# A change to a kernel

A Trainium2 kernel in raw Bass. Each change is traced through the code before it is run; then its result is given, and at the end why.

## The inputs

From the reference program:

~~~python
kernel_name = 'mk_conv_preact_d2_conv_nchw256_0dce19'
~~~

The reference program's inputs, by name, type and shape:

~~~text
x: float32 [16, 256, 64, 64]
L0_conv_W_qkv: float32 [384, 256]
L0_conv_W_out: float32 [256, 128]
L0_conv_b_out: float32 [256]
L0_conv_g_norm: float32 [256]
L0_conv_g_out: float32 [256]
L1_conv_w_qkv: float32 [768, 256]
L1_conv_w_dw: float32 [768, 1, 5, 5]
L1_conv_w_pw: float32 [96, 8, 8]
L1_conv_w_proj: float32 [256, 512]
L1_conv_bn_gamma: float32 [256]
L1_conv_bn_beta: float32 [256]
L1_conv_bn_mean: float32 [256]
L1_conv_bn_var: float32 [256]
~~~

## The kernel

This version passes the check below. Parts that the changes do not touch are left out, as marked.

~~~python
from contextlib import ExitStack
import math
import numpy as np
import concourse.bass as bass
from concourse import mybir
F32, F16 = mybir.dt.float32, mybir.dt.float16
ALU, ACT = mybir.AluOpType, mybir.ActivationFunctionType
AX = mybir.AxisListType.X
RMAX = bass.bass_isa.ReduceOp.max
IMAGES, CH, H, W = 16, 256, 64, 64
N = H * W
P = 128
KT = CH // P
C = 512
NC = N // C
HALF = N // 2
TP = 124
DU = 9
HEADS0, D0 = 4, 32
HID = HEADS0 * D0
D1 = 8
PAIRS = 2
QUADS = 4
TY = 3
TAPS = 5
RB = 4
NH = 4
NB = H // RB
WP = W + TAPS - 1
GCOL = TAPS * D1 * RB
CONVS = QUADS * TY
SLOTS = CONVS + 2 * TY
WS = 1024.0
XS0, XS1 = 1024.0, 64.0
PROJ = 1.0 / (WS * XS1)
CI, CONE, CG8, CM32, CM8, CMGT, CTS, CSEL = (128 * j for j in range(8))
CSC = CSEL + 32
E_RMS, E_DEN, E_GN, L_XS0, L_RMS, CNUM = range(6)
# ... lines 39 to 52 left out
def bc(ap, shape):
    return ap.broadcast_to(shape)
def two_layers(nc, x, cst, w0t, vecs, woutt, w1t, pwp, dwp, wpd, wpa, out):
    ctx = ExitStack()
    with ctx:
        def sb(name, shape, dt=F32):
            return ctx.enter_context(nc.sbuf_tensor(name, shape, dt))
        def sem(name):
            return ctx.enter_context(nc.semaphore(name))
        w1_d = nc.dram_tensor("w1_split", (PAIRS, P, 2 * KT * TY * P), F16, kind="Internal").ap()
        wc_d = nc.dram_tensor("wc_split", (PAIRS * CONVS, P, 4 * 2 * GCOL), F16, kind="Internal").ap()
        X = sb("X", [P, KT, N])
        XN = sb("XN", [P, NC, 2, KT, C], F16)
        QKV = sb("QKV", [P, TY, 2, RB, NB + 1, WP], F16)
        CT = sb("CT", [P, 2, 4, NB * WP], F16)
        CW = sb("CW", [P, 2, 4, 2, TAPS, 32], F16)
        OK = sb("OK", [P, 2 * C])
        OV = sb("OV", [P, 2 * C])
        OQ = sb("OQ", [P, 2, 2 * C])
        QA = sb("QA", [P, RB, 2 * C])
        KTb = sb("KTb", [P, 2, 4, P])
        VTb = sb("VTb", [P, 2, 4, P + 1])
        DN = sb("DN", [P, 2, C])
        W0 = sb("W0", [P, 2, KT, 3 * HID], F16)
        W1 = sb("W1", [P, 2, KT, TY, P], F16)
        WOUT = sb("WOUT", [P, CH])
        WPD = sb("WPD", [P, PAIRS, CH])
        WPA = sb("WPA", [P, 2, CH])
        CO = sb("CO", [P, CSC + CNUM])
        I16 = sb("I16", [P, P], F16)
        PD = sb("PD", [P, CH])
        PA = sb("PA", [P, CH])
        KVM = sb("KVM", [P, P])
        KVS = sb("KVS", [P, P])
        DM = sb("DM", [P, P])
        DMD = sb("DMD", [P, P])
        KS = sb("KS", [P, 2])
        ST = sb("ST", [P, KT, NC, 6])
        MV = sb("MV", [P, KT, 2])
        G4 = sb("G4", [P, 4, 2])
        RS = sb("RS", [P, KT])
        NBI = sb("NBI", [P, KT])
        VEC = sb("VEC", [P, 10, KT])
        MX = sb("MX", [P, 3, 4])
        KSC = sb("KSC", [P, 1])
        SCA = sb("SCA", [P, 1])
        KMX = sb("KMX", [P, NC])
        KB = sb("KB", [P, 2])
        SK = sb("SK", [P, 4])
        QX = sb("QX", [P, 2, 4, HEADS0])
        QSM = sb("QSM", [P, 2, 4, HEADS0])
        QR = sb("QR", [P, 2, 4, HEADS0])
        flat = QKV[:, :, :, :, :, :].rearrange("p a b c d e -> p (a b c d e)").bitcast(F32)
        KBUF, QS, VT = (flat[:, j * N:(j + 1) * N] for j in range(3))
        EKT = KTb
        ctf = CT[:, :, :, :].rearrange("p a b c -> p (a b c)").bitcast(F32)
        HB = ctf[:, 0:NH * KT * C].rearrange("p (s k n) -> p s k n", s=NH, k=KT)
        qaf = QA[:, :, :].rearrange("p a b -> p (a b)")
        SQ = OQ[:, :, :].rearrange("p s (k n) -> p s k n", k=KT)
        SQS = qaf[:, 2 * C:4 * C].rearrange("p (s n) -> p s n", s=2)
        INV = qaf[:, 4 * C:6 * C].rearrange("p (s n) -> p s n", s=2)
        QM = qaf[:, 6 * C:8 * C].rearrange("p (s n) -> p s n", s=2)
        MM = OV[:, 0:CH]
        SM = OV[:, CH:CH + P]
        QF = OK[:, :].rearrange("p (s n) -> p s n", s=2)
        QN = OV[:, :].rearrange("p (s n) -> p s n", s=2)
        xf = XN[:, :, :, :, :].rearrange("p c a k n -> p (c a k n)")
        nw = KT * TY * 2 * P
        W0F = xf.bitcast(F32)[:, 0:KT * 3 * HID].rearrange("p (k n) -> p k n", k=KT)
        W1F = xf.bitcast(F32)[:, N:N + nw].rearrange("p (k n) -> p k n", k=KT)
        W1S = xf[:, N:N + 2 * nw].rearrange("p (q h k n) -> p q h k n", q=PAIRS, h=2, k=KT)
        RAW = xf.bitcast(F32).rearrange("p (c k n) -> p c k n", c=NC, k=KT)
        PW = flat[:, 0:96 * 8]
        DW = flat[:, 1024:1024 + 96 * 20]
        TF = flat[:, 4096:4096 + 2 * 4 * GCOL].rearrange("p (s g n) -> p s g n", s=2, g=4)
        PS = ctx.enter_context(nc.psum_tensor("PS", [P, 8, C], F32))
        ident, ones, g8 = CO[:, CI:CI + P], CO[:, CONE:CONE + P], CO[:, CG8:CG8 + P]
        m32, m8, mgt = CO[:, CM32:CM32 + P], CO[:, CM8:CM8 + P], CO[:, CMGT:CMGT + P]
        tsum, sel = CO[:, CTS:CTS + P], CO[:, CSEL:CSEL + 32]
        def const(j):
            return CO[:, CSC + j:CSC + j + 1]
        s_load = sem("s_load"); s_set = sem("s_set"); s_seta = sem("s_seta"); s_allmax = sem("s_allmax")
# ... lines 135 to 156 left out
        s_conv = sem("s_conv"); s_ev = [sem(f"s_ev{j}") for j in range(TY)]
        s_at = sem("s_at"); s_ak = sem("s_ak"); s_av = sem("s_av"); s_akv = sem("s_akv"); s_kvm = sem("s_kvm")
        s_sel = sem("s_sel"); s_kvs = sem("s_kvs"); s_p = sem("s_p"); s_pa = sem("s_pa"); s_wpa = [sem(f"s_wpa{j}") for j in range(2)]
        s_den = sem("s_den"); s_dln = sem("s_dln"); s_dex = sem("s_dex"); s_qd = sem("s_qd"); s_qa = [sem(f"s_qa{j}") for j in range(2)]
        s_qf = sem("s_qf"); s_qrl = sem("s_qrl"); s_fd = sem("s_fd"); s_fln = sem("s_fln"); s_fex = sem("s_fex")
        s_fq = sem("s_fq"); s_fo = sem("s_fo"); s_fin = sem("s_fin"); s_one = sem("s_one"); s_gate = sem("s_gate")
# ... lines 163 to 165 left out
        def gate(eng, semaphore, value):
            eng.wait_ge(semaphore, value)
            eng.sem_inc(s_gate, 1)
        def slot_steps(n):
            q = n // TY
            steps = {0: [("sel", q - 2, 0), ("trans", q - 1, 0)],
                     1: [("p", q - 2, 0), ("den", q - 2, 0), ("kv", q - 1, 0), ("trans", q - 1, 1)],
                     2: [("den", q - 2, 1), ("kv", q - 1, 1)]}[n % TY]
            return [s for s in steps if 0 <= s[1] < QUADS]
        def rows(ap, b0, nb, t):
            return ap.rearrange("p (b t w) -> p b t w", t=RB, w=W)[:, b0:b0 + nb, t, :]
        def half_rows(part, k, half, t):
            return XN[:, half * NC // 2:(half + 1) * NC // 2, part, k, :].rearrange(
                "p c (b t w) -> p c b t w", t=RB, w=W)[:, :, :, t, :]
        def padded(ty, part, b0, nb, t):
            return QKV[:, ty, part, (t + 2) % RB, b0 + (t + 2) // RB:b0 + (t + 2) // RB + nb, 2:2 + W]
        def stretch(ty, part, ci):
            t = ci // DU
            at = (WP + NB * WP - DU * TP if t < 2 else 0) + TP * (ci % DU)
            return QKV[:, ty, part, t, :, :].rearrange("p b w -> p (b w)")[:, at:at + TP]
        HB8 = C // W
        @block.sync
        def _(sp):
            ld = [(CO[:, :], cst), (W0F, w0t.rearrange("(k p) n -> p k n", p=P)),
                  (W1F, w1t.rearrange("(k p) n -> p k n", p=P)), (PW, pwp), (DW, dwp), (WOUT[:, :], woutt),
                  (WPD[:, :, :], wpd.rearrange("q p n -> p q n"))]
            ld += [(VEC[:, 0:7, :], vecs)]
            for d, s in ld:
                sp.dma_start(d, s).then_inc(s_load, 16)
            for n in range(PAIRS * CONVS):
                sp.wait_ge(s_low, n + 1)
                sp.dma_start(wc_d[n], CW[:, n % 2, :, :, :, :].rearrange("p g h x m -> p (g h x m)")).then_inc(s_wc[n % 2], 16)
            for q in range(PAIRS):
                sp.wait_ge(s_w1f, q + 1)
                sp.dma_start(w1_d[q], W1S[:, q, :, :, :].rearrange("p h k n -> p (h k n)")).then_inc(s_w1s, 16)
            sp.wait_ge(s_w1s, 16 * PAIRS)
            for m in range(2):
                sp.wait_ge(s_wc[m], 16 * PAIRS * CONVS // 2)
            def raw(img):
                for h in range(2):
                    for k in range(KT):
                        cs = slice(h * NC // 2, (h + 1) * NC // 2)
                        sp.dma_start(RAW[:, cs, k, :],
                                     x_v[img, :, k, h * HALF:(h + 1) * HALF].rearrange("p (c n) -> p c n", n=C)
                                     ).then_inc(s_raw[h], 16)
            raw(0)
            with sp.Fori(0, IMAGES) as img:
                for h in range(2):
                    sp.wait_ge(s_out[h], img * 16 + 16)
                    sp.dma_start(X[:, :, h * HALF:(h + 1) * HALF], x_v[img, :, :, h * HALF:(h + 1) * HALF]).then_inc(s_x[h], 16)
                with sp.Fori(0, PAIRS) as pair:
                    pp = img * PAIRS + pair
                    sp.wait_ge(s_pj, pp * TY * NC + 1)
                    sp.dma_start(W1[:, :, :, :, :].rearrange("p h k t n -> p (h k t n)"), w1_d[pair]).then_inc(s_w1, 16)
                    for n in range(CONVS):
                        q, ty = n // TY, n % TY
                        sp.wait_ge(s_conv, pp * CONVS + n + 1)
                        sp.dma_start(CW[:, n % 2, :, :, :, :].rearrange("p g h x m -> p (g h x m)"),
                                     wc_d[pair * CONVS + n]).then_inc(s_cw[n % 2], 16)
                        if q == 0:
                            sp.wait_ge(s_plo, pp * TY * NC + (ty + 1) * NC)
                        for g in range(4):
                            src = QKV[32 * q + 8 * g:32 * q + 8 * g + 8, ty, :, :, :, :]
                            for half in range(2):
                                sp.dma_start(CT[64 * half:64 * half + 64, n % 2, g, :],
                                             src[:, :, :, half:half + NB, :].rearrange("c h t b w -> c (h t) (b w)")
                                             ).then_inc(s_ct[n % 2], 16)
                        if ty == 0:
                            sp.wait_ge(s_p, pp * QUADS + q + 1)
                            sp.dma_start(WPA[:, q % 2, :], wpa[pair * QUADS + q]).then_inc(s_wpa[q % 2], 16)
                sp.wait_ge(s_pj, (img + 1) * PAIRS * TY * NC + 1)
                raw((img + 1) % IMAGES)
                for h in range(2):
                    sp.wait_ge(s_fin, (img * PAIRS + 1) * 2 * NC + (h + 1) * NC + 1)
                    sp.dma_start(out_v[img, :, :, h * HALF:(h + 1) * HALF], X[:, :, h * HALF:(h + 1) * HALF]).then_inc(s_out[h], 16)
            for h in range(2):
                sp.wait_ge(s_out[h], 16 * IMAGES + 16)
                sp.wait_ge(s_raw[h], 16 * KT * (IMAGES + 1))
        @block.gpsimd
        def _(pool):
            pool.wait_ge(s_set, 1)
            pool.partition_all_reduce(MX[:, 1, :], MX[:, 0, :], P, RMAX).then_inc(s_allmax, 1)
            pool.memset(VTb[:, :, :, P:P + 1], 1.0).then_inc(s_one, 1)
            def affine(c, s, signal, src):
                for k in range(KT):
                    pool.tensor_scalar(HB[:, s, k, :], src(k, c), RS[:, k:k + 1], NBI[:, k:k + 1],
                                       ALU.mult, ALU.add).then_inc(signal, 1)
            with pool.Fori(0, IMAGES) as img:
                gate(pool, s_gn, img * 2 + 1)
                for c in range(-2, NC):
# ... lines 256 to 259 left out
                    if c + 2 < NC:
                        pool.wait_ge(s_sq, img * 2 * NC + 2 * (c + 2) + 2)
                        if c >= 0:
                            pool.wait_ge(s_ss, img * NC + c + 1)
                        pool.tensor_tensor(SQS[:, c % 2, :], SQ[:, c % 2, 0, :], SQ[:, c % 2, 1, :], ALU.add).then_inc(s_sqs, 1)
                for c in range(NC + 2):
                    d = c - 2
# ... lines 267 to 290 left out
                for k in range(KT):
                    pool.tensor_scalar(X[:, k, :], X[:, k, :], VEC[:, 8, k:k + 1], None, ALU.add).then_inc(s_bias, 1)
                with pool.Fori(0, PAIRS) as pair:
                    pp = img * PAIRS + pair
                    for n in range(SLOTS):
                        for what, q, h in slot_steps(n):
                            if what == "den":
                                pool.wait_ge(s_dex, pp * 2 * QUADS + 2 * q + h + 1)
                                part = OQ[:, q % 2, h * C:(h + 1) * C]
                                pool.tensor_tensor(part, part, DN[:, h, :], ALU.mult).then_inc(s_qd, 1)
                    for c in range(NC):
                        t, bh = c % RB, c // RB
                        if c >= 2:
                            pool.wait_ge(s_fd, pp * NC + c - 1)
                            pool.wait_ge(s_fq, pp * NC + c - 1)
                        else:
                            pool.wait_ge(s_at, pp * 2 * QUADS + 2 * QUADS)
                        pool.tensor_tensor(QF[:, c % 2, :].rearrange("p (b w) -> p b w", w=W),
                                           padded(2, 0, HB8 * bh, HB8, t), padded(2, 1, HB8 * bh, HB8, t),
                                           ALU.add).then_inc(s_qf, 1)
        def attend0(act, img, d):
            cols = slice(d * C, (d + 1) * C)
            act.wait_ge(s_kmx, img * NC + d + 1)
            act.activation(KBUF[:, cols], PS[:, 2 + d % 2, :], ACT.Copy).then_inc(s_kc, 1)
            act.wait_ge(s_vp, img * NC + d + 1)
            act.activation(VT[:, cols], PS[:, 5, :], ACT.Copy, scale=KSC[:, 0:1]).then_inc(s_vc, 1)
            act.wait_ge(s_qsub, img * NC + d + 1)
            act.activation(QM[:, d % 2, :], QM[:, d % 2, :], ACT.Exp, scale=KSC[:, 0:1]).then_inc(s_qe, 1)
        @block.scalar
        def _(act):
# ... lines 321 to 324 left out
            act.activation(I16[:, :], ident, ACT.Copy).then_inc(s_seta, 1)
            act.activation(VEC[:, 7, :], VEC[:, 6, :], ACT.Ln, bias=const(E_GN)).then_inc(s_seta, 1)
            act.wait_ge(s_seta, 2)
            act.activation(VEC[:, 7, :], VEC[:, 7, :], ACT.Exp, scale=-0.5).then_inc(s_seta, 1)
            for n in range(PAIRS * CONVS):
                act.wait_ge(s_tw, 4 * (n + 1))
# ... lines 331 to 333 left out
            def rstd(count):
                act.wait_ge(s_gvar, count)
                act.activation(RS[:, :], G4[:, 2, :], ACT.Ln, bias=const(E_GN)).then_inc(s_gln, 1)
                act.wait_ge(s_gln, count)
                act.activation(RS[:, :], RS[:, :], ACT.Exp, scale=-0.5).then_inc(s_grs, 1)
            def rms(c, img, ready, ln, inv, used, shift):
                act.wait_ge(ready, img * NC + c + 1)
                if c >= 2:
                    act.wait_ge(used, img * NC + c - 1)
                act.activation(INV[:, c % 2, :], PS[:, c % 2, :], ACT.Ln, bias=const(E_RMS)).then_inc(ln, 1)
                act.wait_ge(ln, img * NC + c + 1)
                act.activation(INV[:, c % 2, :], INV[:, c % 2, :], ACT.Exp, scale=-0.5, bias=const(shift)).then_inc(inv, 1)
            rstd(1)
            with act.Fori(0, IMAGES) as img:
                act.wait_ge(s_gn, img * 2 + 1)
                for c in range(-2, NC + 5):
                    if 0 <= c < NC:
                        rms(c, img, s_ss, s_ln, s_inv, s_xn, L_XS0)
                    if 0 <= c - 1 < NC:
# ... lines 353 to 359 left out
                    if c + 2 < NC:
                        if c + 2 >= 2:
                            act.wait_ge(s_sqs, img * NC + c + 1)
                        for k in range(KT):
                            act.activation(SQ[:, c % 2, k, :], RAW[:, c + 2, k, :], ACT.Square, scale=RS[:, k:k + 1],
                                           bias=NBI[:, k:k + 1]).then_inc(s_sq, 1)
                for h in range(2):
                    act.wait_ge(s_kb, img + 1)
# ... lines 368 to 389 left out
                with act.Fori(0, PAIRS) as pair:
                    pp = img * PAIRS + pair
                    for n in range(TY * NC):
                        ty, t, bh = n // NC, n % RB, n % NC // RB
                        act.wait_ge(s_pj, pp * TY * NC + n + 2)
                        act.activation(padded(ty, 0, HB8 * bh, HB8, t), PS[:, n % 4, :].rearrange("p (b w) -> p b w", w=W),
                                       ACT.Copy, scale=PROJ).then_inc(s_phi, 1)
                    for u in range(DU):
                        act.wait_ge(s_dt, pp * DU + u + 1)
                        if u >= 2:
                            act.wait_ge(s_dkv, pp * DU + u - 1)
                        act.activation(KTb[0:TP, u % 2, :, :].rearrange("p j m -> p (j m)"), PS[0:TP, 4, :], ACT.Relu,
                                       scale=MX[0:TP, 1, 1:2]).then_inc(s_dk, 1)
                    for n in range(SLOTS):
                        for what, q, h in slot_steps(n):
                            i = pp * 2 * QUADS + 2 * q + h
                            if what == "trans":
                                act.wait_ge(s_at, i + 1)
                                if 2 * q + h >= 2:
                                    act.wait_ge(s_akv, i - 1)
                                act.activation(KTb[:, h, :, :].rearrange("p j m -> p (j m)"), PS[:, 4, :], ACT.Copy).then_inc(s_ak, 1)
                            if what == "den":
                                act.wait_ge(s_den, i + 1)
                                if q >= 1:
                                    act.wait_ge(s_qd, i - 1)
                                act.activation(DN[:, h, :], PS[:, 7, :], ACT.Ln, bias=const(E_DEN)).then_inc(s_dln, 1)
                                act.wait_ge(s_dln, i + 1)
                                act.activation(DN[:, h, :], DN[:, h, :], ACT.Exp, scale=-1.0).then_inc(s_dex, 1)
                        for what, q, h in slot_steps(n):
                            if what == "den" and h == 1:
                                act.wait_ge(s_qd, pp * 2 * QUADS + 2 * q + 2)
                                act.dma_start(QA[32 * q:32 * q + 32, :, :], OQ[:, q % 2, :]).then_inc(s_qa[q % 2], 16)
                        if n < CONVS and n % TY != 1:
                            q, ty = n // TY, n % TY
                            act.wait_ge(s_conv, pp * CONVS + n + 3)
                            if ty == 0 and q >= 1:
                                act.wait_ge(s_at, pp * 2 * QUADS + 2 * q)
                            if ty == 2 and q >= 2:
                                act.wait_ge(s_qa[q % 2], (pp * (QUADS // 2) + q // 2) * 16)
                            act.activation((OK[:, :] if ty == 0 else OQ[:, q % 2, :]).rearrange("p (a b) -> p a b", a=2),
                                           PS[:, 2 * (n % 2):2 * (n % 2) + 2, :], ACT.Relu, scale=SCA[:, 0:1]).then_inc(s_ev[ty], 1)
                    for c in range(NC):
                        act.wait_ge(s_fd, pp * NC + c + 1)
                        if c >= 2:
                            act.wait_ge(s_fq, pp * NC + c - 1)
                        act.activation(DN[:, c % 2, :], PS[:, 4 + c % 2, :], ACT.Ln, bias=const(E_DEN)).then_inc(s_fln, 1)
                        act.wait_ge(s_fln, pp * NC + c + 1)
                        act.activation(DN[:, c % 2, :], DN[:, c % 2, :], ACT.Exp, scale=-1.0).then_inc(s_fex, 1)
                rstd(img * 2 + 3)
        @block.vector
        def _(dve):
            V = nc.vector
            chain = [0]
            def link(ins):
                chain[0] += 1
                ins.then_inc(s_setg, 1)
                dve.wait_ge(s_setg, chain[0])
# ... lines 447 to 453 left out
            for j, a in enumerate((W0F, W1F, PW, DW)):
                link(V.tensor_reduce(MX[:, 0, j:j + 1], a if j > 1 else a.rearrange("p k n -> p (k n)"), AX, ALU.max,
                                     apply_absolute_value=True))
            V.tensor_scalar(SK[:, 0:1], MX[:, 0, 0:1], 1.0, None, ALU.mult).then_inc(s_set, 1)
            dve.wait_ge(s_allmax, 1)
            link(V.tensor_scalar(MX[:, 1, :], MX[:, 1, :], 1e-30, None, ALU.max))
# ... lines 460 to 490 left out
            def stats(c, src):
                for k in range(KT):
                    V.bn_stats(ST[:, k, c, :], src(k, c)).then_inc(s_bn, 1)
            def of_raw(k, c):
                return RAW[:, c, k, :]
            def of_x(k, c):
                return X[:, k, c * C:(c + 1) * C]
            LINKS = 7
            def step(ins, value):
                ins.then_inc(s_dchain, 1)
                dve.wait_ge(s_dchain, value)
            def moments(count):
                done = (count - 1) * LINKS
                gate(dve, s_bn, count * KT * NC)
                V.bn_aggr(MV[:, 0, :], ST[:, 0, :, :].rearrange("p a b -> p (a b)")).then_inc(s_dchain, 1)
                step(V.bn_aggr(MV[:, 1, :], ST[:, 1, :, :].rearrange("p a b -> p (a b)")), done + 2)
                step(V.tensor_copy(G4[:, 0, :], MV[:, :, 0]), done + 3)
                step(V.tensor_tensor(G4[:, 1, :], MV[:, :, 0], MV[:, :, 0], ALU.mult), done + 4)
                V.tensor_tensor(G4[:, 1, :], MV[:, :, 1], G4[:, 1, :], ALU.add).then_inc(s_gin, 1)
            def variance(count):
                done = (count - 1) * LINKS + 4
                dve.wait_ge(s_gavg, count)
                step(V.tensor_copy(G4[:, 0:2, :], PS[:, 7, 0:4].rearrange("p (a b) -> p a b", a=2)), done + 1)
                step(V.tensor_tensor(G4[:, 2, :], G4[:, 0, :], G4[:, 0, :], ALU.mult), done + 2)
                V.tensor_tensor(G4[:, 2, :], G4[:, 1, :], G4[:, 2, :], ALU.subtract).then_inc(s_gvar, 1)
            def affine_map(count, scale):
                dve.wait_ge(s_grs, count)
                step(V.tensor_scalar(RS[:, :], RS[:, :], scale, None, ALU.mult), count * LINKS)
                V.scalar_tensor_tensor(out=NBI[:, :], in0=G4[:, 0, :], scalar=-1.0, in1=RS[:, :], op0=ALU.mult,
                                       op1=ALU.mult).then_inc(s_gn, 1)
            for h in range(2):
                dve.wait_ge(s_raw[h], 16 * KT)
                for c in range(h * NC // 2, (h + 1) * NC // 2):
                    stats(c, of_raw)
            moments(1)
            variance(1)
            affine_map(1, 1.0)
            def attend1(pp):
                for n in range(TY * NC):
                    ty, t, bh = n // NC, n % RB, n % NC // RB
                    dve.wait_ge(s_phi, pp * TY * NC + n + 1)
                    V.scalar_tensor_tensor(out=padded(ty, 1, HB8 * bh, HB8, t),
                                           in0=PS[:, n % 4, :].rearrange("p (b w) -> p b w", w=W), scalar=PROJ,
                                           in1=padded(ty, 0, HB8 * bh, HB8, t), op0=ALU.mult,
                                           op1=ALU.subtract).then_inc(s_plo, 1)
                for u in range(DU):
                    dve.wait_ge(s_dt, pp * DU + u + 1)
                    if u >= 2:
                        dve.wait_ge(s_dkv, pp * DU + u - 1)
                    V.tensor_scalar(VTb[0:TP, u % 2, :, 0:P], PS[0:TP, 5, :].rearrange("p (j m) -> p j m", j=4),
                                    MX[0:TP, 1, 1:2], None, ALU.mult).then_inc(s_dv, 1)
                dve.wait_ge(s_dkv, pp * DU + DU)
                V.tensor_tensor(KVM[:, :], PS[:, 7, 0:P], m8, ALU.mult).then_inc(s_dkm, 1)
                V.tensor_copy(KS[:, 0:1], PS[:, 7, P:P + 1]).then_inc(s_dks, 1)
                dve.wait_ge(s_dks, pp * 2 + 1)
                V.tensor_scalar(DMD[:, :], m8, KS[:, 0:1], None, ALU.mult).then_inc(s_dks, 1)
                dve.wait_ge(s_dtr, pp + 1)
                V.tensor_copy(KVS[:, :], PS[:, 6, 0:P]).then_inc(s_dkm, 1)
                dve.wait_ge(s_dp, pp + 1)
                V.tensor_copy(PD[:, :], PS[:, 6, CH:2 * CH]).then_inc(s_pd, 1)
                for n in range(SLOTS):
                    for what, q, h in slot_steps(n):
                        i = pp * 2 * QUADS + 2 * q + h
                        if what == "trans":
                            dve.wait_ge(s_at, i + 1)
                            if 2 * q + h >= 2:
                                dve.wait_ge(s_akv, i - 1)
                            V.tensor_copy(VTb[:, h, :, 0:P], PS[:, 5, :].rearrange("p (j m) -> p j m", j=4)).then_inc(s_av, 1)
                        if what == "kv" and h == 1:
                            dve.wait_ge(s_akv, i + 1)
                            V.tensor_tensor(KVM[:, :], PS[:, 6, 0:P], mgt, ALU.mult).then_inc(s_kvm, 1)
                            V.tensor_copy(KS[:, 0:1], PS[:, 6, P:P + 1]).then_inc(s_kvm, 1)
                        if what == "sel":
                            j = pp * QUADS + q
                            dve.wait_ge(s_sel, j + 1)
                            V.tensor_copy(KVS[:, 0:32], PS[:, 6, CH:CH + 32]).then_inc(s_kvs, 1)
                            V.tensor_copy(KS[:, 1:2], PS[:, 6, CH + 32:CH + 33]).then_inc(s_kvs, 1)
                            dve.wait_ge(s_kvs, j * 3 + 2)
                            if q >= 1:
                                dve.wait_ge(s_den, pp * 2 * QUADS + 2 * q)
                            V.tensor_scalar(DM[:, :], mgt, KS[:, 1:2], None, ALU.mult).then_inc(s_kvs, 1)
                        if what == "p":
                            dve.wait_ge(s_p, pp * QUADS + q + 3)
                            V.tensor_copy(PA[32 * q:32 * q + 32, :], PS[32 * q:32 * q + 32, 6, CH:2 * CH]).then_inc(s_pa, 1)
                    if n < CONVS and n % TY == 1:
                        q = n // TY
                        dve.wait_ge(s_conv, pp * CONVS + n + 3)
                        if q >= 1:
                            dve.wait_ge(s_at, pp * 2 * QUADS + 2 * q)
                        V.tensor_scalar(OV[:, :].rearrange("p (a b) -> p a b", a=2), PS[:, 2 * (n % 2):2 * (n % 2) + 2, :],
                                        SCA[:, 0:1], None, ALU.mult).then_inc(s_ev[1], 1)
            STATS = {2: (0,), 3: (1,), 4: (2, 3), 5: (4, 5), 6: (6, 7)}
            def finish(img, pp, last):
                for c in range(NC + 2):
                    if c < NC:
                        dve.wait_ge(s_qf, pp * NC + c + 1)
                        V.tensor_scalar(QF[:, c % 2, :], QF[:, c % 2, :], 0.0, MX[:, 1, 1:2], ALU.max, ALU.mult).then_inc(s_qrl, 1)
                    d = c - 1
                    if 0 <= d < NC:
                        dve.wait_ge(s_fex, pp * NC + d + 1)
                        if d >= 2:
                            dve.wait_ge(s_fo, pp * NC + d - 1)
                        V.tensor_tensor(QN[:, d % 2, :], QF[:, d % 2, :], DN[:, d % 2, :], ALU.mult).then_inc(s_fq, 1)
                    d = c - 2
                    if d >= 0:
                        t, bh = d % RB, d // RB
                        dve.wait_ge(s_fo, pp * NC + d + 1)
                        dve.wait_ge(s_bias, (img + 1) * KT)
                        for k in range(KT):
                            xs = rows(X[:, k, :], HB8 * bh, HB8, t)
                            V.scalar_tensor_tensor(out=xs, in0=PS[:, 2 * (d % 2) + k, :].rearrange("p (b w) -> p b w", w=W),
                                                   scalar=VEC[:, 7, k:k + 1], in1=xs, op0=ALU.mult, op1=ALU.add).then_inc(s_fin, 1)
                    if last and c in STATS:
                        for e in STATS[c]:
                            if e % (NC // 2) == 0:
                                dve.wait_ge(s_raw[e // (NC // 2)], (img + 2) * 16 * KT)
                            stats(e, of_raw)
                    if last and c == NC - 1:
                        moments(img * 2 + 3)
                    if last and c == NC:
                        variance(img * 2 + 3)
                if last:
                    affine_map(img * 2 + 3, 1.0)
# ... lines 614 to 687 left out
        def _(pe):
            MM_ = nc.tensor.matmul
            SPLIT = ((0, 0), (1, 0), (0, 1))
            def gavg(count):
                pe.wait_ge(s_gin, count)
                MM_(PS[:, 7, 0:4], g8, G4[:, 0:2, :].rearrange("p a b -> p (a b)"), start=True, stop=True).then_inc(s_gavg, 1)
            def total(img, c, ready, signal, used):
                pe.wait_ge(ready, img * NC + c + 1)
                if c >= 2:
                    pe.wait_ge(used, img * NC + c - 1)
                MM_(PS[:, c % 2, :], ones, SQS[:, c % 2, :], start=True, stop=True).then_inc(signal, 1)
            def turn_q(img, d):
                pe.wait_ge(s_qn, img * NC + d + 1)
                if d >= 1:
                    pe.wait_ge(s_qs, img * NC + d)
                for j in range(4):
                    last = nc.tensor.transpose(PS[:, 6, j * P:(j + 1) * P], QM[:, d % 2, j * P:(j + 1) * P], ident)
                last.then_inc(s_qt, 1)
# ... lines 706 to 722 left out
                        for k in range(KT):
                            for a, b in SPLIT:
                                last = MM_(PS[:, bank, j * P:(j + 1) * P], XN[:, d, b, k, j * P:(j + 1) * P], W0[:, a, k, o:o + HID],
                                           start=(i == 0), stop=(i == 3 * KT - 1))
                                i += 1
                    last.then_inc(signal, 1)
            def attend1(img, pair):
                pp = img * PAIRS + pair
                pe.wait_ge(s_w1, pp * 16 + 16)
                pe.wait_ge(s_fin, pp * 2 * NC + 1)
                for n in range(TY * NC):
                    ty, t, bh = n // NC, n % RB, n % NC // RB
                    if n in (0, RB):
                        pe.wait_ge(s_lo1, img * NC + (n // RB + 1) * NC // 2)
                    if n >= 4:
                        pe.wait_ge(s_plo, pp * TY * NC + n - 3)
# ... lines 739 to 770 left out
                for n in range(SLOTS):
                    for what, q, h in slot_steps(n):
                        i = pp * 2 * QUADS + 2 * q + h
                        j4 = pp * QUADS + q
                        if what == "trans":
# ... lines 776 to 780 left out
                            for src, bank in ((OK, 4), (OV, 5)):
                                for j in range(4):
                                    at = h * C + j * P
                                    last = nc.tensor.transpose(PS[:, bank, j * P:(j + 1) * P], src[:, at:at + P], ident)
                            last.then_inc(s_at, 1)
                        if what == "kv":
                            pe.wait_ge(s_ak, i + 1)
                            pe.wait_ge(s_av, i + 1)
                            if h == 0:
                                if q >= 1:
                                    pe.wait_ge(s_pa, j4)
                                else:
                                    pe.wait_ge(s_pd, pp + 1)
# ... lines 794 to 796 left out
                            last.then_inc(s_akv, 1)
                        if what == "sel":
                            pe.wait_ge(s_kvm, j4 * 2 + 2)
                            MM_(PS[:, 6, CH:CH + 32], KVM[:, :], sel, start=True, stop=True)
                            MM_(PS[:, 6, CH + 32:CH + 33], tsum, KS[:, 0:1], start=True, stop=True).then_inc(s_sel, 1)
                        if what == "p":
                            pe.wait_ge(s_kvs, j4 * 3 + 3)
                            pe.wait_ge(s_wpa[q % 2], (pp * (QUADS // 2) + q // 2 + 1) * 16)
                            MM_(PS[32 * q:32 * q + 32, 6, CH:2 * CH], KVS[:, 0:32], WPA[:, q % 2, :], start=True,
                                stop=True).then_inc(s_p, 1)
                        if what == "den":
                            pe.wait_ge(s_ev[2], j4 + 1)
                            if 2 * q + h >= 1:
                                pe.wait_ge(s_dln, i)
                            MM_(PS[:, 7, :], DM[:, :], OQ[:, q % 2, h * C:(h + 1) * C], start=True, stop=True).then_inc(s_den, 1)
                    if n < CONVS:
                        m = n % 2
                        q, ty = n // TY, n % TY
                        uses = CONVS // 2
                        pe.wait_ge(s_cw[m], (pp * uses + n // 2 + 1) * 16)
                        pe.wait_ge(s_ct[m], (pp * uses + n // 2 + 1) * 128)
                        if n >= 2:
                            pq, pt = (n - 2) // TY, (n - 2) % TY
                            pe.wait_ge(s_ev[pt], pp * QUADS + pq + 1)
                        for ch in range(2):
                            i = 0
                            for a in range(2):
                                for dx in range(TAPS):
                                    for g in range(4):
                                        mv = CT[:, m, g, :].rearrange("p (b w) -> p b w", w=WP)[:, ch * HB8:(ch + 1) * HB8, dx:dx + W]
                                        last = MM_(PS[32 * g:32 * g + 32, 2 * m + ch, :].rearrange("p (b w) -> p b w", w=W),
                                                   CW[:, m, g, a, dx, :], mv, start=(i == 0), stop=(i == 2 * TAPS - 1))
                                    i += 1
                        last.then_inc(s_conv, 1)
            def finish(img, pp, last_pair):
                for c in range(NC + 1):
                    if c < NC:
                        pe.wait_ge(s_qrl, pp * NC + c + 1)
                        if c >= 2:
                            pe.wait_ge(s_fln, pp * NC + c - 1)
                        MM_(PS[:, 4 + c % 2, :], DMD[:, :], QF[:, c % 2, :], start=True, stop=True).then_inc(s_fd, 1)
                    if last_pair and c == NC:
                        gavg(img * 2 + 3)
                    d = c - 1
                    if d >= 0:
                        t, bh = d % RB, d // RB
                        pe.wait_ge(s_fq, pp * NC + d + 1)
                        if d == 0:
                            for m in range(2):
                                pe.wait_ge(s_qa[m], (pp + 1) * (QUADS // 2) * 16)
                            pe.wait_ge(s_pa, (pp + 1) * QUADS)
                        if d >= 2:
                            pe.wait_ge(s_fin, pp * 2 * NC + 2 * (d - 1) + 1)
                        for k in range(KT):
                            MM_(PS[:, 2 * (d % 2) + k, :], PD[:, k * P:(k + 1) * P], QN[:, d % 2, :], start=True, stop=False)
                            last = MM_(PS[:, 2 * (d % 2) + k, :], PA[:, k * P:(k + 1) * P], QA[:, t, bh * C:(bh + 1) * C],
                                       start=False, stop=True)
                        last.then_inc(s_fo, 1)
            pe.wait_ge(s_load, 16 * 8)
            pe.wait_ge(s_seta, 3)
            pe.wait_ge(s_one, 1)
# ... lines 858 to 867 left out
                def turn_k(d):
                    pe.wait_ge(s_ke, img * 2 + 1 + d // (NC // 2))
                    if d >= 2:
                        pe.wait_ge(s_ekt, img * NC + d - 1)
                    for j in range(4):
                        at = d * C + j * P
                        last = nc.tensor.transpose(PS[:, 2 + d % 2, j * P:(j + 1) * P], KBUF[:, at:at + P], ident)
                    last.then_inc(s_ket, 1)
# ... lines 876 to 905 left out
def kernel(x, L0_conv_W_qkv, L0_conv_W_out, L0_conv_b_out, L0_conv_g_norm, L0_conv_g_out, L1_conv_w_qkv,
# ... lines 907 to 927 left out
    wpa = np.repeat(wp[1].reshape(PAIRS * QUADS, 32, 1, CH), RB, axis=2).reshape(PAIRS * QUADS, P, CH)
# ... lines 929 to 939 left out
    for name, a in arrays.items():
        a = np.ascontiguousarray(a)
        given["in_" + name] = a
        args.append(nc.dram_tensor("in_" + name, a.shape, mybir.dt.from_np(a.dtype), kind="ExternalInput").ap())
    args.append(nc.dram_tensor("out_y", (IMAGES, CH, N), F32, kind="ExternalOutput").ap())
# ... lines 945 to 948 left out
~~~

## The check

Each version is built for the chip and then run in the instruction-level simulator with its race detector on. The run must end, and the outputs must be finite and agree with the reference within bounds. A version can fail by a data race, a semaphore race, a deadlock, NaN or inf, wrong values, a read of memory that it has not written, or a refusal by the build. The simulator fills memory that was never written with NaN and refuses most reads of bytes that still belong to an earlier tile.

## Change 1, to the kernel above

~~~diff
--- before.py
+++ after.py
@@ -29,7 +29,7 @@
 WP = W + TAPS - 1
 GCOL = TAPS * D1 * RB
 CONVS = QUADS * TY
-SLOTS = CONVS + 2 * TY
+SLOTS = CONVS + 5
 WS = 1024.0
 XS0, XS1 = 1024.0, 64.0
 PROJ = 1.0 / (WS * XS1)
@@ -114,8 +114,7 @@
         QM = qaf[:, 6 * C:8 * C].rearrange("p (s n) -> p s n", s=2)
         MM = OV[:, 0:CH]
         SM = OV[:, CH:CH + P]
-        QF = OK[:, :].rearrange("p (s n) -> p s n", s=2)
-        QN = OV[:, :].rearrange("p (s n) -> p s n", s=2)
+        QF, FD, QN = (ctf[:, a * C:b * C].rearrange("p (s n) -> p s n", n=C) for a, b in ((0, 3), (3, 5), (5, 7)))
         xf = XN[:, :, :, :, :].rearrange("p c a k n -> p (c a k n)")
         nw = KT * TY * 2 * P
         W0F = xf.bitcast(F32)[:, 0:KT * 3 * HID].rearrange("p (k n) -> p k n", k=KT)
@@ -169,9 +168,14 @@
         def slot_steps(n):
             q = n // TY
             steps = {0: [("sel", q - 2, 0), ("trans", q - 1, 0)],
-                     1: [("p", q - 2, 0), ("den", q - 2, 0), ("kv", q - 1, 0), ("trans", q - 1, 1)],
-                     2: [("den", q - 2, 1), ("kv", q - 1, 1)]}[n % TY]
-            return [s for s in steps if 0 <= s[1] < QUADS]
+                     1: [("den", q - 2, 0), ("p", q - 2, 0), ("kv", q - 1, 0), ("den", q - 2, 1), ("trans", q - 1, 1)],
+                     2: [("kv", q - 1, 1)]}[n % TY]
+            steps = [s for s in steps if 0 <= s[1] < QUADS]
+            if n == CONVS:
+                steps += [("q", 0, 0), ("q", 0, 1)]
+            if n == CONVS + 2:
+                steps += [("fd", 0, 0), ("fd", 0, 1)]
+            return steps
         def rows(ap, b0, nb, t):
             return ap.rearrange("p (b t w) -> p b t w", t=RB, w=W)[:, b0:b0 + nb, t, :]
         def half_rows(part, k, half, t):
@@ -208,6 +212,9 @@
                         sp.dma_start(RAW[:, cs, k, :],
                                      x_v[img, :, k, h * HALF:(h + 1) * HALF].rearrange("p (c n) -> p c n", n=C)
                                      ).then_inc(s_raw[h], 16)
+            def output_weights(pp, pair, q):
+                sp.wait_ge(s_p, pp * QUADS + q + 1)
+                sp.dma_start(WPA[:, q % 2, :], wpa[pair * QUADS + q]).then_inc(s_wpa[q % 2], 16)
             raw(0)
             with sp.Fori(0, IMAGES) as img:
                 for h in range(2):
@@ -230,9 +237,9 @@
                                 sp.dma_start(CT[64 * half:64 * half + 64, n % 2, g, :],
                                              src[:, :, :, half:half + NB, :].rearrange("c h t b w -> c (h t) (b w)")
                                              ).then_inc(s_ct[n % 2], 16)
-                        if ty == 0:
-                            sp.wait_ge(s_p, pp * QUADS + q + 1)
-                            sp.dma_start(WPA[:, q % 2, :], wpa[pair * QUADS + q]).then_inc(s_wpa[q % 2], 16)
+                        if ty == 0 and q >= 1:
+                            output_weights(pp, pair, q - 1)
+                    output_weights(pp, pair, QUADS - 1)
                 sp.wait_ge(s_pj, (img + 1) * PAIRS * TY * NC + 1)
                 raw((img + 1) % IMAGES)
                 for h in range(2):
@@ -246,6 +253,16 @@
             pool.wait_ge(s_set, 1)
             pool.partition_all_reduce(MX[:, 1, :], MX[:, 0, :], P, RMAX).then_inc(s_allmax, 1)
             pool.memset(VTb[:, :, :, P:P + 1], 1.0).then_inc(s_one, 1)
+            def take_q(pp, c):
+                t, bh = c % RB, c // RB
+                if c >= 3:
+                    pool.wait_ge(s_fd, pp * NC + c - 2)
+                    pool.wait_ge(s_fq, pp * NC + c - 2)
+                elif c == 0:
+                    pool.wait_ge(s_conv, pp * CONVS + CONVS + 2)
+                pool.tensor_tensor(QF[:, c % 3, :].rearrange("p (b w) -> p b w", w=W),
+                                   padded(2, 0, HB8 * bh, HB8, t), padded(2, 1, HB8 * bh, HB8, t),
+                                   ALU.add).then_inc(s_qf, 1)
             def affine(c, s, signal, src):
                 for k in range(KT):
                     pool.tensor_scalar(HB[:, s, k, :], src(k, c), RS[:, k:k + 1], NBI[:, k:k + 1],
@@ -298,16 +315,10 @@
                                 pool.wait_ge(s_dex, pp * 2 * QUADS + 2 * q + h + 1)
                                 part = OQ[:, q % 2, h * C:(h + 1) * C]
                                 pool.tensor_tensor(part, part, DN[:, h, :], ALU.mult).then_inc(s_qd, 1)
-                    for c in range(NC):
-                        t, bh = c % RB, c // RB
-                        if c >= 2:
-                            pool.wait_ge(s_fd, pp * NC + c - 1)
-                            pool.wait_ge(s_fq, pp * NC + c - 1)
-                        else:
-                            pool.wait_ge(s_at, pp * 2 * QUADS + 2 * QUADS)
-                        pool.tensor_tensor(QF[:, c % 2, :].rearrange("p (b w) -> p b w", w=W),
-                                           padded(2, 0, HB8 * bh, HB8, t), padded(2, 1, HB8 * bh, HB8, t),
-                                           ALU.add).then_inc(s_qf, 1)
+                            if what == "q":
+                                take_q(pp, h)
+                    for c in range(2, NC):
+                        take_q(pp, c)
         def attend0(act, img, d):
             cols = slice(d * C, (d + 1) * C)
             act.wait_ge(s_kmx, img * NC + d + 1)
@@ -343,6 +354,13 @@
                 act.activation(INV[:, c % 2, :], PS[:, c % 2, :], ACT.Ln, bias=const(E_RMS)).then_inc(ln, 1)
                 act.wait_ge(ln, img * NC + c + 1)
                 act.activation(INV[:, c % 2, :], INV[:, c % 2, :], ACT.Exp, scale=-0.5, bias=const(shift)).then_inc(inv, 1)
+            def invert(pp, c):
+                act.wait_ge(s_fd, pp * NC + c + 1)
+                if c >= 2:
+                    act.wait_ge(s_fq, pp * NC + c - 1)
+                act.activation(FD[:, c % 2, :], PS[:, 4 + c % 2, :], ACT.Ln, bias=const(E_DEN)).then_inc(s_fln, 1)
+                act.wait_ge(s_fln, pp * NC + c + 1)
+                act.activation(FD[:, c % 2, :], FD[:, c % 2, :], ACT.Exp, scale=-1.0).then_inc(s_fex, 1)
             rstd(1)
             with act.Fori(0, IMAGES) as img:
                 act.wait_ge(s_gn, img * 2 + 1)
@@ -415,6 +433,8 @@
                                 act.activation(DN[:, h, :], PS[:, 7, :], ACT.Ln, bias=const(E_DEN)).then_inc(s_dln, 1)
                                 act.wait_ge(s_dln, i + 1)
                                 act.activation(DN[:, h, :], DN[:, h, :], ACT.Exp, scale=-1.0).then_inc(s_dex, 1)
+                            if what == "fd":
+                                invert(pp, h)
                         for what, q, h in slot_steps(n):
                             if what == "den" and h == 1:
                                 act.wait_ge(s_qd, pp * 2 * QUADS + 2 * q + 2)
@@ -428,13 +448,8 @@
                                 act.wait_ge(s_qa[q % 2], (pp * (QUADS // 2) + q // 2) * 16)
                             act.activation((OK[:, :] if ty == 0 else OQ[:, q % 2, :]).rearrange("p (a b) -> p a b", a=2),
                                            PS[:, 2 * (n % 2):2 * (n % 2) + 2, :], ACT.Relu, scale=SCA[:, 0:1]).then_inc(s_ev[ty], 1)
-                    for c in range(NC):
-                        act.wait_ge(s_fd, pp * NC + c + 1)
-                        if c >= 2:
-                            act.wait_ge(s_fq, pp * NC + c - 1)
-                        act.activation(DN[:, c % 2, :], PS[:, 4 + c % 2, :], ACT.Ln, bias=const(E_DEN)).then_inc(s_fln, 1)
-                        act.wait_ge(s_fln, pp * NC + c + 1)
-                        act.activation(DN[:, c % 2, :], DN[:, c % 2, :], ACT.Exp, scale=-1.0).then_inc(s_fex, 1)
+                    for c in range(2, NC):
+                        invert(pp, c)
                 rstd(img * 2 + 3)
         @block.vector
         def _(dve):
@@ -525,6 +540,9 @@
             moments(1)
             variance(1)
             affine_map(1, 1.0)
+            def relu_q(pp, c):
+                dve.wait_ge(s_qf, pp * NC + c + 1)
+                V.tensor_scalar(QF[:, c % 3, :], QF[:, c % 3, :], 0.0, MX[:, 1, 1:2], ALU.max, ALU.mult).then_inc(s_qrl, 1)
             def attend1(pp):
                 for n in range(TY * NC):
                     ty, t, bh = n // NC, n % RB, n % NC // RB
@@ -572,6 +590,8 @@
                         if what == "p":
                             dve.wait_ge(s_p, pp * QUADS + q + 3)
                             V.tensor_copy(PA[32 * q:32 * q + 32, :], PS[32 * q:32 * q + 32, 6, CH:2 * CH]).then_inc(s_pa, 1)
+                        if what == "q":
+                            relu_q(pp, h)
                     if n < CONVS and n % TY == 1:
                         q = n // TY
                         dve.wait_ge(s_conv, pp * CONVS + n + 3)
@@ -581,16 +601,15 @@
                                         SCA[:, 0:1], None, ALU.mult).then_inc(s_ev[1], 1)
             STATS = {2: (0,), 3: (1,), 4: (2, 3), 5: (4, 5), 6: (6, 7)}
             def finish(img, pp, last):
-                for c in range(NC + 2):
-                    if c < NC:
-                        dve.wait_ge(s_qf, pp * NC + c + 1)
-                        V.tensor_scalar(QF[:, c % 2, :], QF[:, c % 2, :], 0.0, MX[:, 1, 1:2], ALU.max, ALU.mult).then_inc(s_qrl, 1)
+                for c in range(1, NC + 2):
+                    if c + 1 < NC:
+                        relu_q(pp, c + 1)
                     d = c - 1
                     if 0 <= d < NC:
                         dve.wait_ge(s_fex, pp * NC + d + 1)
                         if d >= 2:
                             dve.wait_ge(s_fo, pp * NC + d - 1)
-                        V.tensor_tensor(QN[:, d % 2, :], QF[:, d % 2, :], DN[:, d % 2, :], ALU.mult).then_inc(s_fq, 1)
+                        V.tensor_tensor(QN[:, d % 2, :], QF[:, d % 3, :], FD[:, d % 2, :], ALU.mult).then_inc(s_fq, 1)
                     d = c - 2
                     if d >= 0:
                         t, bh = d % RB, d // RB
@@ -726,6 +745,14 @@
                                            start=(i == 0), stop=(i == 3 * KT - 1))
                                 i += 1
                     last.then_inc(signal, 1)
+            def denominator(pp, c):
+                pe.wait_ge(s_qrl, pp * NC + c + 1)
+                if c >= 2:
+                    pe.wait_ge(s_fln, pp * NC + c - 1)
+                else:
+                    pe.wait_ge(s_ak, (pp + 1) * 2 * QUADS)
+                    pe.wait_ge(s_av, (pp + 1) * 2 * QUADS)
+                MM_(PS[:, 4 + c % 2, :], DMD[:, :], QF[:, c % 3, :], start=True, stop=True).then_inc(s_fd, 1)
             def attend1(img, pair):
                 pp = img * PAIRS + pair
                 pe.wait_ge(s_w1, pp * 16 + 16)
@@ -800,12 +827,15 @@
                             MM_(PS[:, 6, CH:CH + 32], KVM[:, :], sel, start=True, stop=True)
                             MM_(PS[:, 6, CH + 32:CH + 33], tsum, KS[:, 0:1], start=True, stop=True).then_inc(s_sel, 1)
                         if what == "p":
-                            pe.wait_ge(s_kvs, j4 * 3 + 3)
                             pe.wait_ge(s_wpa[q % 2], (pp * (QUADS // 2) + q // 2 + 1) * 16)
                             MM_(PS[32 * q:32 * q + 32, 6, CH:2 * CH], KVS[:, 0:32], WPA[:, q % 2, :], start=True,
                                 stop=True).then_inc(s_p, 1)
+                        if what == "fd":
+                            denominator(pp, h)
                         if what == "den":
                             pe.wait_ge(s_ev[2], j4 + 1)
+                            if h == 0:
+                                pe.wait_ge(s_kvs, j4 * 3 + 3)
                             if 2 * q + h >= 1:
                                 pe.wait_ge(s_dln, i)
                             MM_(PS[:, 7, :], DM[:, :], OQ[:, q % 2, h * C:(h + 1) * C], start=True, stop=True).then_inc(s_den, 1)
@@ -829,26 +859,24 @@
                                     i += 1
                         last.then_inc(s_conv, 1)
             def finish(img, pp, last_pair):
-                for c in range(NC + 1):
-                    if c < NC:
-                        pe.wait_ge(s_qrl, pp * NC + c + 1)
-                        if c >= 2:
-                            pe.wait_ge(s_fln, pp * NC + c - 1)
-                        MM_(PS[:, 4 + c % 2, :], DMD[:, :], QF[:, c % 2, :], start=True, stop=True).then_inc(s_fd, 1)
+                for c in range(1, NC + 1):
+                    if c + 1 < NC:
+                        denominator(pp, c + 1)
                     if last_pair and c == NC:
                         gavg(img * 2 + 3)
                     d = c - 1
                     if d >= 0:
                         t, bh = d % RB, d // RB
                         pe.wait_ge(s_fq, pp * NC + d + 1)
+                        if d >= 2:
+                            pe.wait_ge(s_fin, pp * 2 * NC + 2 * (d - 1) + 1)
+                        for k in range(KT):
+                            MM_(PS[:, 2 * (d % 2) + k, :], PD[:, k * P:(k + 1) * P], QN[:, d % 2, :], start=True, stop=False)
                         if d == 0:
                             for m in range(2):
                                 pe.wait_ge(s_qa[m], (pp + 1) * (QUADS // 2) * 16)
                             pe.wait_ge(s_pa, (pp + 1) * QUADS)
-                        if d >= 2:
-                            pe.wait_ge(s_fin, pp * 2 * NC + 2 * (d - 1) + 1)
                         for k in range(KT):
-                            MM_(PS[:, 2 * (d % 2) + k, :], PD[:, k * P:(k + 1) * P], QN[:, d % 2, :], start=True, stop=False)
                             last = MM_(PS[:, 2 * (d % 2) + k, :], PA[:, k * P:(k + 1) * P], QA[:, t, bh * C:(bh + 1) * C],
                                        start=False, stop=True)
                         last.then_inc(s_fo, 1)
~~~

### Trace

**Step 1. The diff, hunk by hunk.**
- `SLOTS` goes from 18 to 17.
- `QF` (3 slots), `FD` (2) and `QN` (2) become views of `ctf`, that is, of `CT`. `OK`, `OV` and `DN` lose these uses.
- `slot_steps`: both `den` steps now sit in slots n%3==1, in the order den0, p, kv0, den1, trans1. "q" is added at slot 12 and "fd" at slot 14.
- Sync: the `WPA` load moves to one quad later (`output_weights`).
- Pool: `take_q` has three `QF` slots; c==0 waits on `s_conv` instead of `s_at`.
- Scalar: `invert` writes `FD`; c=0,1 run at slot 14.
- Vector: `relu_q` c=0,1 run at slot 12; `finish` starts at c=1.
- PE: `denominator` writes banks 4 and 5 and adds `s_ak`/`s_av` waits. The `s_kvs` wait moves from p to den h==0. In `finish`, the PD products come before the `s_qa`/`s_pa` waits.

**Step 2. SLOTS.** The last slot is n=16. There n%3==1 and q=5, so it gives den(3,0), p(3), den(3,1). Slot 15 gives sel(3). Every step is still issued with 17 slots.

**Step 3. Views of CT.** `CT` holds 2*4*1088 = 8704 F16, or 4352 F32 per partition. QF covers 0..1535, FD 1536..2559 and QN 2560..3583, so all fit. Could a conv still be reading these bytes? Scalar waits `pp * CONVS + n + 3` for conv n, so conv 11 is the count +14, and `take_q` waits `pp * CONVS + CONVS + 2`, also +14. All convs have finished by then. The next pair's CT loads wait on `s_plo`. That needs PE's projections behind `s_fin, pp * 2 * NC + 1`, which come after every read of QN, FD and QF. Next image's HB writes follow `gate(pool, s_gn, ...)`, signalled after the last finish. Ordered.

**Step 4. QF, FD and QN rotation.** For c=3, `take_q` waits `s_fd` and `s_fq` >= pp*8+1, so chunk 0 has been read both times. FD slot c%2 waits `s_fq` >= c-1. QN d=2 waits `s_fo` >= 1. The read of relu's result by the QN product on the same engine passes through `s_qrl`, `s_fd` and `s_fex`. No race appears, and the last trip c=7 waits for count 6 (chunk 5), the right holder of slot 7%3=1 (4%3=1, already covered).

**Step 5. WPA.** `s_p` runs two ahead: Vector waits `pp * QUADS + q + 3` for p(q). `output_weights(q)` waits pp*4+q+1, which is p(q-2), the previous user of slot q%2. p(0) on PE is at slot 7 and its load is issued at Sync's n=3. p(2)'s load at n=9 waits for p(0). No cycle comes from this loop by itself.

**Step 6. The moved `s_kvs` wait.** den(q,0) now precedes p(q) on PE and carries `pe.wait_ge(s_kvs, j4 * 3 + 3)`, so KVS and DM are written before either reads them.

**Step 7. The moved den(q,1) on PE.** It waits `if 2 * q + h >= 1: pe.wait_ge(s_dln, i)`. For pp=0 and den(0,1), i=1, so it needs the Ln of den(0,0). Which Scalar slot issues that Ln? Scalar walks the same `slot_steps`, so it is Scalar's slot 7 (q=7//3=2, den(0,0)).

What must Scalar finish before slot 7? Slot 6 ends with the evacuation of conv 6, where q=2 and ty=0: `if ty == 0 and q >= 1: act.wait_ge(s_at, pp * 2 * QUADS + 2 * q)`, that is `s_at` >= 4.

Which steps make `s_at` reach 4? One increment per trans: trans(0,0) slot 3, trans(0,1) slot 4, trans(1,0) slot 6, trans(1,1) slot 7. The fourth is in PE's slot 7, and its new order is den(0,0), p(0), kv(1,0), den(0,1), trans(1,1).

**Step 8. The cycle run by hand.** PE in slot 7: den(0,0) goes once `s_ev[2]` and `s_kvs` allow. p(0) goes. kv(1,0) goes after `s_pa`. den(0,1) then waits for `s_dln` >= 1. Scalar stands in slot 6 at `s_at` >= 4, with `s_at` at 3 and its first `s_dln` increment in slot 7. PE's trans(1,1) is behind den(0,1) in PE's program order. Each waits for the other.

In the earlier order, slot 7 on PE was p, den(0,0), kv, trans(1,1). den(0,0) at pp=0 has no `s_dln` wait, and den(0,1) came in slot 8. Scalar was therefore released from slot 6 before PE needed the Ln.

**Step 9. Could a head start on a semaphore open it?** Other semaphores, such as `s_conv` and `s_p`, carry one, and lines 163 to 165 and the set-up are left out. For `s_dln`, Scalar's own `act.wait_ge(s_dln, i + 1)` sits between the Ln and the in-place Exp on DN. With a head start that wait would not guard the pair, and the passing kernel relies on it. For `s_at`, Scalar and Vector wait `i + 1` before copying banks 4 and 5, so an early count would let them read before the transposes. Both counts start at zero. No other printed instruction increments `s_dln` or `s_at`, and the change adds none.

**Step 10. Remaining places.** `denominator` for c<2 waits for all eight `s_ak` and `s_av`, so banks 4 and 5 are free. The PD products for k=0 and k=1 go to different banks, 2*(d%2)+k, so one start does not clear the other's bits (the Trainium skill's PSUM page puts the cleared region at one 2 KiB bank over the quadrants written). The d=0 products into banks 0 and 1 follow `s_fq`, which Vector issues after its read of conv 10; d=1 follows `s_ev[2]`, awaited by den(3,0). Pool's operands are all in SBUF, as that engine requires.

**Step 11. Weighing.** The only fault found is the cycle of Step 8. It depends on program order alone, so every schedule meets it, first at pp=0 in slot 7, well before the new QF/FD/QN accesses run. The forecast is a deadlock between PE at den(0,1) and Scalar at the evacuation of conv 6.

Verdict before the run: it deadlocks (chance of passing: 3 in 100).

### Result

The version deadlocked.

~~~text
DeadlockException: Deadlock detected!
simulate(): machine quiescent with 15 timeline(s) still parked — deadlock:
  Core 0: PE waits for ACT, ACT waits for PE.
  The program has branches, so an instruction said to be still to come may never run.
  Core 0: PE is stuck at I-4903 (Matmult, kernel.py:841): s_dln (Sem206) is 0 and must be >= 1. ACT I-1374 (Activation, kernel.py:433) would add 1, but comes 1 instruction after I-1372, where ACT is stuck; 7 more instructions would add to it.
  Core 0: ACT is stuck at I-1372 (Activation, kernel.py:449): s_at (Sem194) is 3 and must be >= 4. PE I-4484 (Matmult, kernel.py:811) adds 1 on each pass of its loop, a
~~~

## Trying a fix

Step 8 found this cycle: PE at den(0,1) wants `s_dln` 1 (now 0), ACT at conv 6's evacuation wants `s_at` 4 (now 3). The message's tail is cut. A repair must issue trans(1,1) before den(0,1); swapping them in `slot_steps` keeps both den steps in one slot.

~~~diff
--- before.py
+++ after.py
@@ -169,5 +169,5 @@
             q = n // TY
             steps = {0: [("sel", q - 2, 0), ("trans", q - 1, 0)],
-                     1: [("den", q - 2, 0), ("p", q - 2, 0), ("kv", q - 1, 0), ("den", q - 2, 1), ("trans", q - 1, 1)],
+                     1: [("den", q - 2, 0), ("p", q - 2, 0), ("kv", q - 1, 0), ("trans", q - 1, 1), ("den", q - 2, 1)],
                      2: [("kv", q - 1, 1)]}[n % TY]
             steps = [s for s in steps if 0 <= s[1] < QUADS]
~~~

PE now raises `s_at` to 4 before den(0,1) waits, so Scalar leaves slot 6 and issues the Ln of den(0,0). In Scalar's slot 7 the copy for trans(1,1) needs only `s_at` 4 and `s_akv` 2, both available by then. The same order holds for slots 10 and 13. The remaining risk is a fault that the early stop hid, in the `CT` views, the early `denominator` calls or a left-out wait; the counts recounted there agree. Chance of passing: 85 in 100.

The patched version passed the check.

The run confirms that the swap cures the fault and that no second fault showed in the check; the patched version was not run on a chip. Only the place of den(q-2,1) ahead of trans(q-1,1) within the slot is given up; both den steps stay in one slot and `SLOTS` stays 17. The "must" before the run is too strong: issuing Scalar's Ln of den(0,0) ahead of its evacuation of conv 6 would break this cycle as well; that was not run. The first kernel's place for it, n%3==2, would also break the cycle, with 18 slots. The other hunks were not tested alone.

## Why change 1 failed

The deciding rule comes from the code: each engine issues its list in order, and a wait blocks everything behind it. The two waits also stand in the first passing kernel. There den(0,1) came in slot 8, after trans(1,1), and den(0,0) had no wait on `s_dln` at pp=0. A chip would hang too, because the circular waits are part of the program; a chip was not run.

The trace in hindsight. Steps 7 and 8 decided it, and both hold. Step 4 is false in "c=7 waits for count 6 (chunk 5)": `take_q` waits `pp * NC + c - 2`, so count 5, chunk 4, which is the holder of slot 1 (4%3=1, while 5%3=2). Its conclusion stands. Step 9 touched on left-out lines 163 to 165; the message, with `s_dln` at 0 and `s_at` at 3 after three transpose steps, settles that neither semaphore had a head start. The trace named no second fault, and the run showed none: the QF, FD and QN views of Steps 3 and 4 also stand in the patched version, which passed.

To carry over. When steps are reordered inside a slot list that several engines share, list for each moved wait the slot in which the other engine signals it, and check that the other engine's own earlier waits need nothing, directly or through a third engine, that is now placed behind the moved one.
